# A change to a kernel

A Trainium2 kernel in raw Bass. Each change is traced through the code before it is run; then its result is given, and at the end why.

## The inputs

From the reference program:

~~~python
kernel_name = 'mk_flamingo_gated_d1_seqx_r4_157ac0'
~~~

The reference program's inputs, by name, type and shape:

~~~text
x: float32 [32, 128, 512]
ctx_2048: float32 [32, 128, 512]
g_xattn: float32 [1]
g_ffn: float32 [1]
L0_xattn_Wq: float32 [512, 512]
L0_xattn_bq: float32 [512]
L0_xattn_Wk: float32 [512, 512]
L0_xattn_bk: float32 [512]
L0_xattn_Wv: float32 [512, 512]
L0_xattn_bv: float32 [512]
L0_xattn_Wo: float32 [512, 512]
L0_xattn_bo: float32 [512]
L0_ffn_weight: float32 [512, 512]
L0_ffn_bias: float32 [512]
L0_ffn_x_tensor_scale: float32 []
~~~

## The kernel

This version passes the check below. Parts that the changes do not touch are left out, as marked.

~~~python
from contextlib import ExitStack
import concourse.bass as bass
from concourse import mybir
F32 = mybir.dt.float32
F32R = mybir.dt.float32r
BF16 = mybir.dt.bfloat16
I32 = mybir.dt.int32
ALU = mybir.AluOpType
ACT = mybir.ActivationFunctionType
AX_X = mybir.AxisListType.X
UNROLL = 4
EPS = 1e-5
EXPONENT = 0x7F800000
F8_MAX, F4_MAX = 448.0, 6.0
MASKED = -1e30
class Tile:
    def __init__(self, n, k):
        self.n, self.k = n, k
    def __sub__(self, d):
        return Tile(self.n, self.k - d)
    def __add__(self, d):
        return Tile(self.n, self.k + d)
    def done(self, each=1, ring=1):
        at = (self.k // ring + 1) * each
        return at if self.n is None else self.n * (UNROLL // ring * each) + at
    def link(self, each, j):
        return self.done(each) - (each - j)
    def index(self):
        return self.k if self.n is None else self.n * UNROLL + self.k
def build(nc, x, ctx_in, g_xattn, g_ffn, Wq, bq, Wk, bk, Wv, bv, Wo, bo, Wf, bf, x_scale, out):
    NT, P, D = x.shape
    H, HD = 16, 32
    KC = D // P
    QD = 32
    NQ = P // QD
    NPI = 4
    PAIR = 2 * H
    BLK = 16
    NB = D // BLK
    LAST = NT + 2
    LOOP0 = 6
    LOOPS = (NT - 2 - LOOP0) // UNROLL
    LOOP1 = LOOP0 + UNROLL * LOOPS
    LN, QS = 5, 8
    T0 = Tile(None, 0)
    def valid(t):
        return t.n is not None or 0 <= t.k < NT
    def wait(eng, sem, t, each=1, ring=1):
        if valid(t):
            eng.wait_ge(sem, t.done(each, ring))
    with ExitStack() as stack:
        def sb(name, shape, dt=F32):
            return stack.enter_context(nc.sbuf_tensor(name, shape, dt))
        def sem(name):
            return stack.enter_context(nc.semaphore(name))
# ... lines 56 to 64 left out
        bvB = sb("bvB", [P, D])
        gbo = sb("gbo", [P, D])
        gbf = sb("gbf", [P, D])
        braw = sb("braw", [P, 2, D])
        half = sb("half", [P, 1])
        g2 = sb("g2", [P, 2])
        tg = sb("tg", [P, 2])
# ... lines 72 to 82 left out
        QA = sb("QA", [P, 2, D])
        KA = sb("KA", [P, D])
        KBD = sb("KBD", [P, NQ, D])
        vN = sb("vN", [P, 2, D])
        v_dram = nc.dram_tensor("v_scratch", [2, P, D], F32, kind="Internal").ap()
        VV = sb("VV", [P, 2, D])
# ... lines 89 to 91 left out
        PT = sb("PT", [P, D])
        PBD = sb("PBD", [P, NQ, D])
# ... lines 94 to 111 left out
        ln2 = sb("ln2", [P, 16])
        blk = sb("blk", [P, 8, NB])
        bhi = [oTh, oTl]
        wraw = [sb("wraw0", [P, KC, D]), sb("wraw1", [P, KC, D]), KBD, PBD]
        wraw.append(wraw[0])
        wblk = braw[:, :, :].rearrange("p a (i b) -> p (a i) b", b=KC * NB)
        banks = [stack.enter_context(nc.psum_tensor(f"bank{b}", [P, D], F32)) for b in range(8)]
        b_Wo, b_cT, b_Q, b_K, b_V, b_S, b_PV, b_oT = banks
        b_xT, b_F = b_oT, b_K
        b_dT = b_cT[:, 0:D // 2].bitcast(BF16)
        W_BANK = [0, 1, 2, 3, 4, 5, 6, 0, 5, 6, 0, 5, 0, 6, 0, 6]
        def bank_free(m):
            return max([n + 1 for n in range(m) if W_BANK[n] == W_BANK[m]], default=0)
        x_in = [sem("x_in0"), sem("x_in1")]
        c_in = [sem("c_in0"), sem("c_in1")]
        v_out = [sem("v_out0"), sem("v_out1")]
        v_in = [sem("v_in0"), sem("v_in1")]
        stored = [sem("stored0"), sem("stored1")]
        const_in, w_in, wz = sem("const_in"), [sem(f"w_in{i}") for i in range(5)], sem("wz")
        set_pool, set_dve, set_act, set_pe = sem("set_pool"), sem("set_dve"), sem("set_act"), sem("set_pe")
        set_hi, set_lo, wq_dve, wq_pool = sem("set_hi"), sem("set_lo"), sem("wq_dve"), sem("wq_pool")
        set_wf, kbd_zero, pbd_zero = sem("set_wf"), sem("kbd_zero"), sem("pbd_zero")
        ln1_dve, ln1_ag, ln1_pow, xhat_ok, xb_ok = sem("ln1_dve"), sem("ln1_ag"), sem("ln1_pow"), sem("xhat_ok"), sem("xb_ok")
        xT_mm, xT_hi, xT_lo = sem("xT_mm"), sem("xT_hi"), sem("xT_lo")
        cT_mm, cT_hi, cT_lo = sem("cT_mm"), sem("cT_hi"), sem("cT_lo")
        Q_mm, K_mm, V_mm = sem("Q_mm"), sem("K_mm"), sem("V_mm")
        QA_ok, KA_ok, KBD_ok, vN_ok, vraw_ok = sem("QA_ok"), sem("KA_ok"), sem("KBD_ok"), sem("vN_ok"), sem("vraw_ok")
# ... lines 139 to 141 left out
        Wo_mm, x1_ok, x1b_ok = sem("Wo_mm"), sem("x1_ok"), sem("x1b_ok")
# ... lines 143 to 146 left out
        fs_ok, out_ok = sem("fs_ok"), sem("out_ok")
        def blocks(ap):
            return ap.rearrange("p (b k) -> p b k", k=BLK)
        def per_block(ap, nb=NB):
            return ap.unsqueeze(2).to_broadcast([P, nb, BLK])
        def groups(ap):
            return ap.rearrange("p (b g) -> p b g", g=PAIR)
        def per_group(ap):
            return ap.unsqueeze(2).to_broadcast([P, H, PAIR])
        def by_head(ap):
            return ap.rearrange("p (h d) -> p h d", d=HD)
        def by_token(ap):
            return ap.rearrange("p (v h) -> p h v", h=H)
        def steps(eng, step, setup=()):
            for s in range(LOOP0):
                step(Tile(None, s))
                if s < len(setup):
                    setup[s]()
            with eng.Fori(0, LOOPS) as n:
                for u in range(UNROLL):
                    step(Tile(n, LOOP0 + u))
            for s in range(LOOP1, LAST + 1):
                step(Tile(None, s))
        block = stack.enter_context(nc.Block())
        @block.sync
        def _(sp):
            def load_w(i, w):
                sp.dma_start(wraw[i][:, :, :], w.rearrange("(a p) k -> p a k", p=P)).then_inc(w_in[i], 16)
            def dram_row(t):
                return t.index() if t.n is None else sp.snap(t.index())
            def load_x(t):
                src = x[dram_row(t), :, :]
                wait(sp, xhat_ok, t - 2)
                wait(sp, xb_ok, t - 2)
                sp.dma_start(xin[:, t.k % 2, :], src).then_inc(x_in[t.k % 2], 16)
            def load_c(t):
                src = ctx_in[dram_row(t), :, :]
                wait(sp, cT_mm, t - 2)
                sp.dma_start(cin[:, t.k % 2, :], src).then_inc(c_in[t.k % 2], 16)
            load_x(T0)
            load_w(0, Wq)
            load_c(T0)
            load_w(1, Wk)
            load_w(2, Wv)
            load_x(T0 + 1)
            load_c(T0 + 1)
            load_w(3, Wo)
            sp.wait_ge(set_pe, KC)
            load_w(4, Wf)
            def step(s):
                if valid(s + 2):
                    load_x(s + 2)
                if valid(s):
                    wait(sp, PV_mm, s - 2)
                if valid(s + 2):
                    load_c(s + 2)
                t = s
                if valid(t):
                    slot = t.k % 2
                    wait(sp, v_in[slot], t - 2, 16, 2)
                    sp.wait_ge(vN_ok, t.done())
                    sp.dma_start(v_dram[slot], vN[:, slot, :]).then_inc(v_out[slot], 16)
                    sp.wait_ge(v_out[slot], t.done(16, 2))
                    sp.dma_start(VV[:, slot, :].rearrange("p (q d) -> p q d", d=HD),
                                 v_dram[slot].rearrange("(q m) (g d) -> (m g) q d", m=2 * NQ, g=H))\
                        .then_inc(v_in[slot], 16)
                t = s - 3
                if valid(t):
                    dst = out[dram_row(t), :, :]
                    sp.wait_ge(out_ok, t.done())
                    sp.dma_start(dst, obuf[:, t.k % 2, :]).then_inc(stored[t.k % 2], 16)
            steps(sp, step)
            for slot in range(2):
                sp.wait_ge(stored[slot], 16 * (NT // 2))
        @block.gpsimd
        def _(pool):
# ... lines 223 to 228 left out
            pool.tensor_copy(ident16[:, :], ident[:, :]).then_inc(set_pool, 1)
            def first_rsqrt(t, stats, chain, signal):
                pool.wait_ge(chain, t.link(LN, 2))
                pool.tensor_tensor(stats[:, 9:10], stats[:, 8:9], half[:, :], ALU.pow).then_inc(signal, 1)
            def residual(t):
                wait(pool, x1_ok, t - 4)
                if t.n is None and t.k == 0:
                    pool.wait_ge(set_dve, 2)
                pool.tensor_tensor(xb[:, t.k % 4, :], xin[:, t.k % 2, :], gbo[:, :], ALU.add).then_inc(xb_ok, 1)
            def wait_normalise(t):
                pool.wait_ge(ln1_dve, t.done(LN))
                wait(pool, xT_mm, t - 2)
            def normalise(t):
                pool.tensor_scalar(xhat[:, t.k % 2, :], xin[:, t.k % 2, :], ln1[:, 11:12], ln1[:, 12:13],
                                   ALU.add, ALU.mult).then_inc(xhat_ok, 1)
            def step(s):
                t = s + 1
                if valid(t):
                    first_rsqrt(t, ln1, ln1_dve, ln1_pow)
                    residual(t)
                    wait_normalise(t)
                t = s - 3
                if valid(t):
                    pool.wait_ge(sq_ok, t.done())
                    wait(pool, xdq_ok, t - 1)
                    pool.tensor_tensor(rq[:, :], sq[:, :], cq[:, :], ALU.subtract).then_inc(rq_ok, 1)
                t = s + 1
                if valid(t):
                    normalise(t)
                t = s - 1
                if valid(t):
                    pool.wait_ge(rec_ok, t.done())
                    wait(pool, PT_ok, t - 1)
                    pool.tensor_tensor(groups(pn[:, :]), groups(pe_[:, :]), per_group(srec[:, :]),
                                       ALU.mult).then_inc(pn_ok, 1)
                t = s - 2
                if valid(t):
                    first_rsqrt(t, ln2, ln2_dve, ln2_pow)
                    wait(pool, out_ok, t - 2)
                    pool.tensor_tensor(x1b[:, t.k % 2, :], x1[:, :], gbf[:, :], ALU.add).then_inc(x1b_ok, 1)
                t = s
                if valid(t):
                    pool.wait_ge(vraw_ok, t.done())
                    if t.n is None and t.k == 0:
                        pool.wait_ge(const_in, 16 * 8)
                    pool.tensor_tensor(vN[:, t.k % 2, :], vN[:, t.k % 2, :], bvB[:, :], ALU.add).then_inc(vN_ok, 1)
                t = s - 3
                if valid(t):
                    pool.wait_ge(fs_ok, t.done())
                    wait(pool, stored[t.k % 2], t - 2, 16, 2)
                    pool.tensor_tensor(obuf[:, t.k % 2, :], fs[:, :], x1b[:, t.k % 2, :], ALU.add)\
                        .then_inc(out_ok, 1)
                t = s - 2
                if valid(t):
                    pool.wait_ge(blk_ok, t.done(QS))
                    wait(pool, sq_ok, t - 1)
                    pool.tensor_tensor(blocks(yq[:, :]), blocks(xh2[:, :]), per_block(blk[:, 7, :]),
                                       ALU.mult).then_inc(y_ok, 1)
                t = s + 1
                if valid(t):
                    low_ctx(t)
            def low_ctx(t):
                pool.wait_ge(cT_hi, t.done(2))
                pool.tensor_tensor(cTl[:, :], cTf[:, :], cTh[:, :].bitcast(F32), ALU.subtract).then_inc(cT_lo, 1)
            def behind_step0():
                pool.wait_ge(set_pe, 4 * KC)
                pool.memset(PBD[:, :, :], 0.0).then_inc(pbd_zero, 1)
                pool.wait_ge(wq_dve, 2)
                pool.partition_all_reduce(wst[:, 1:2], wst[:, 0:1], P, bass.bass_isa.ReduceOp.max)\
                    .then_inc(wq_pool, 1)
            first_rsqrt(T0, ln1, ln1_dve, ln1_pow)
            wait_normalise(T0)
            normalise(T0)
            residual(T0)
            low_ctx(T0)
            pool.wait_ge(set_pe, 3 * KC)
            pool.memset(KBD[:, :, :], 0.0).then_inc(kbd_zero, 1)
            steps(pool, step, [behind_step0])
        @block.scalar
        def _(act):
            for b, src in enumerate((bq, bk)):
                act.dma_start(braw[0:QD + 1:QD, b, :], src.unsqueeze(0).to_broadcast([2, D])).then_inc(const_in, 16)
            for dst, src, n in ((g2[:, 0:1], g_xattn, 1), (g2[:, 1:2], g_ffn, 1), (gbo[:, :], bo, D),
                                (gbf[:, :], bf, D), (bvB[:, :], bv, D)):
                act.dma_start(dst, src.unsqueeze(0).to_broadcast([P, n])).then_inc(const_in, 16)
            act.dma_start(ts[:, :], x_scale.to_broadcast([P, 1])).then_inc(const_in, 16)
            def high(i):
                for k in range(KC):
                    m = KC * i + k
                    act.wait_ge(set_pe, m + 1)
                    act.activation(WTh[i][:, k, :], banks[W_BANK[m]][:, :], ACT.Copy).then_inc(set_hi, 1)
            def high_x(t):
                act.wait_ge(xT_mm, t.done())
                wait(act, Q_mm, t - 1)
                act.activation(xTh[:, :], b_xT[:, :], ACT.Copy).then_inc(xT_hi, 1)
            def high_ctx(t):
                act.wait_ge(cT_mm, t.done())
                wait(act, V_mm, t - 1)
                act.activation(cTh[:, :], b_cT[:, :], ACT.Copy).then_inc(cT_hi, 1)
                wait(act, cT_lo, t - 1)
                act.activation(cTf[:, :], b_cT[:, :], ACT.Copy).then_inc(cT_hi, 1)
            def weight_f():
                for part in range(2):
                    act.wait_ge(set_pe, 4 * KC + part + 1)
                    act.activation(WfT[:, 2 * part:2 * part + 2, :].rearrange("p a n -> p (a n)"),
                                   b_Wo[:, :].bitcast(BF16), ACT.Copy).then_inc(set_wf, 1)
            def step(s):
                t = s - 2
                if valid(t):
                    act.wait_ge(oT_mm, t.done())
                    wait(act, Wo_mm, t - 1)
                    act.activation(oTh[:, :], b_oT[:, :], ACT.Copy).then_inc(oT_hi, 1)
                t = s - 1
                if valid(t):
                    act.wait_ge(sx_ok, t.done())
                    wait(act, pn_ok, t - 1)
                    act.activation(pe_[:, :], sx[:, :], ACT.Exp).then_inc(exp_ok, 1)
                t = s - 3
                if valid(t):
                    act.wait_ge(dT_mm, t.done())
                    wait(act, F_mm, t - 1)
                    act.activation(xdT[:, :], b_dT, ACT.Copy).then_inc(xdT_ok, 1)
                if valid(s + 1):
                    high_x(s + 1)
                t = s - 1
                if valid(t):
                    act.wait_ge(PT_ok, t.done())
                    wait(act, PV_mm, t - 1)
                    if t.n is None and t.k == 0:
                        act.wait_ge(pbd_zero, 1)
                    for c in range(NQ):
                        q = slice(QD * c, QD * c + QD)
                        last = act.activation(PBD[q, c, :], PT[q, :], ACT.Copy)
                    last.then_inc(PBD_ok, 1)
                t = s - 2
                if valid(t):
                    act.wait_ge(ln2_std, t.done())
                    wait(act, y_ok, t - 1)
                    act.activation(xh2[:, :], x1[:, :], ACT.Identity, bias=ln2[:, 11:12],
                                   scale=ln2[:, 12:13]).then_inc(xh2_ok, 1)
                t = s
                if valid(t):
                    act.wait_ge(V_mm, t.done())
                    wait(act, v_out[t.k % 2], t - 2, 16, 2)
                    act.activation(vN[:, t.k % 2, :], b_V[:, :], ACT.Copy).then_inc(vraw_ok, 1)
                t = s - 3
                if valid(t):
                    act.wait_ge(F_mm, t.done())
                    wait(act, out_ok, t - 1)
                    act.activation(fs[:, :], b_F[:, :], ACT.Copy, scale=oscale[:, :]).then_inc(fs_ok, 1)
                if valid(s + 1):
                    high_ctx(s + 1)
                t = s
                if valid(t):
                    act.wait_ge(KA_ok, t.done())
                    wait(act, S_mm, t - 1)
                    if t.n is None and t.k == 0:
                        act.wait_ge(kbd_zero, 1)
                    for j in range(NQ):
                        q = slice(QD * j, QD * j + QD)
                        last = act.activation(KBD[q, j, :], KA[q, :], ACT.Copy)
                    last.then_inc(KBD_ok, 1)
            high(0)
            act.wait_ge(const_in, 16 * 8)
            act.activation(tg[:, :], g2[:, :], ACT.Tanh).then_inc(set_act, 1)
            act.wait_ge(set_dve, 1)
            for b in range(2):
                act.activation(bias[b][0:1, :], braw[0:1, b, :], ACT.Copy).then_inc(set_act, 1)
                act.activation(bhi[b][QD:QD + 1, :], braw[QD:QD + 1, b, :], ACT.Copy).then_inc(set_act, 1)
            high_x(T0)
            high(1)
            high_ctx(T0)
            high(2)
            steps(act, step, [lambda: high(3), lambda: None, weight_f])
        @block.vector
        def _(dve):
            made = [0]
            def chain(ins):
                made[0] += 1
                ins.then_inc(wz, 1)
                dve.wait_ge(wz, made[0])
            def link(ins, signal, t, each, j):
                ins.then_inc(signal, 1)
                dve.wait_ge(signal, t.link(each, j))
            for z in (maskA[:, :], maskB[:, :]):
                dve.memset(z, 0.0)
# ... lines 415 to 417 left out
            for row, r in ((0, 0), (QD, 1)):
                dve.memset(maskA[row:row + 1, :].rearrange("p (c r h) -> p c r h", r=2, h=H)[:, :, r, :], 1.0)
                last = dve.memset(maskB[row:row + 1, :].rearrange("p (b r g) -> p b r g", r=2, g=H)[:, :, 1 - r, :],
                                  MASKED)
            last.then_inc(set_dve, 1)
            def biases():
                dve.wait_ge(set_act, 1)
                dve.tensor_scalar(gbf[:, :], gbf[:, :], tg[:, 1:2], None, ALU.mult)
                dve.tensor_scalar(gbo[:, :], gbo[:, :], tg[:, 0:1], None, ALU.mult).then_inc(set_dve, 1)
                for b in range(2):
                    dve.wait_ge(set_act, 3 + 2 * b)
                    dve.tensor_tensor(bias[b][QD:QD + 1, :], braw[QD:QD + 1, b, :], bhi[b][QD:QD + 1, :].bitcast(F32),
                                      ALU.subtract).then_inc(set_dve, 1)
                chain(dve.tensor_scalar(k6[:, 1:2], ts[:, :], F4_MAX, None, ALU.mult))
                chain(dve.reciprocal(k6[:, 0:1], k6[:, 1:2]))
            def low(i):
                for k in range(KC):
                    m = KC * i + k
                    dve.wait_ge(set_hi, m + 1)
                    dve.tensor_tensor(WTl[i][:, k, :], banks[W_BANK[m]][:, :], WTh[i][:, k, :].bitcast(F32),
                                      ALU.subtract).then_inc(set_lo, 1)
            wf = wraw[4][:, :, :].rearrange("p a k -> p (a k)")
            wy = wraw[1][:, :, :].rearrange("p a k -> p (a k)")
            wdq = wf.bitcast(BF16)[:, 0:KC * D]
            def wb(i):
                return wblk[:, i, :]
            def weight_scales():
                dve.wait_ge(w_in[4], 16)
                chain(dve.tensor_reduce(wb(0), blocks(wf), AX_X, ALU.max, apply_absolute_value=True))
                dve.tensor_reduce(wst[:, 0:1], wb(0), AX_X, ALU.max).then_inc(wq_dve, 2)
                dve.wait_ge(wq_pool, 1)
                chain(dve.tensor_scalar(wst[:, 2:3], wst[:, 1:2], 1.0 / (F8_MAX * F4_MAX), None, ALU.mult))
                chain(dve.tensor_scalar(wst[:, 3:4], wst[:, 2:3], F4_MAX, None, ALU.mult))
                chain(dve.reciprocal(wst[:, 4:5], wst[:, 3:4]))
                chain(dve.tensor_tensor(wst[:, 5:6], wst[:, 2:3], ts[:, :], ALU.mult))
                chain(dve.tensor_tensor(oscale[:, :], wst[:, 5:6], tg[:, 1:2], ALU.mult))
                chain(dve.tensor_scalar(wb(1), wb(0), wst[:, 4:5], F8_MAX, ALU.mult, ALU.min))
                chain(dve.tensor_scalar(wb(2).bitcast(I32), wb(1).bitcast(I32), EXPONENT, None, ALU.bitwise_and))
                chain(dve.tensor_scalar(wb(3), wb(2), 2.0 ** -6, 1.5 * 2.0 ** 20, ALU.max, ALU.mult))
                chain(dve.tensor_tensor(wb(4), wb(1), wb(3), ALU.add))
                chain(dve.tensor_tensor(wb(5), wb(4), wb(3), ALU.subtract))
                chain(dve.tensor_scalar(wb(6), wb(5), 2.0 ** -9, wst[:, 2:3], ALU.max, ALU.mult))
                chain(dve.reciprocal(wb(7), wb(6)))
            def weight_values():
                nw = KC * NB
                chain(dve.tensor_tensor(blocks(wy), blocks(wf), per_block(wb(7), nw), ALU.mult))
                chain(dve.tensor_scalar(wf.bitcast(I32), wy.bitcast(I32), EXPONENT, None, ALU.bitwise_and))
                chain(dve.tensor_scalar(wf, wf, 1.0, 1.5 * 2.0 ** 22, ALU.max, ALU.mult))
                chain(dve.scalar_tensor_tensor(out=wy, in0=wy, scalar=-F4_MAX, in1=wf, op0=ALU.max, op1=ALU.add))
                chain(dve.tensor_tensor(wy, wy, wf, ALU.subtract))
                dve.scalar_tensor_tensor(out=blocks(wdq), in0=blocks(wy), scalar=F4_MAX, in1=per_block(wb(5), nw),
                                         op0=ALU.min, op1=ALU.mult).then_inc(wq_dve, 1)
            def aggregate(t, w, links, ag):
                dve.wait_ge(links, t.link(LN, 1))
                dve.memset(w[:, 14:15], 0.0)
                dve.bn_aggr(w[:, 6:8], w[:, 0:6]).then_inc(ag, 1)
            def variance(t, w, links, ag):
                dve.wait_ge(ag, t.done())
                dve.tensor_scalar(w[:, 8:9], w[:, 7:8], EPS, None, ALU.add).then_inc(links, 1)
            def newton(t, w, links, power, mean):
                dve.wait_ge(power, t.done())
                dve.scalar_tensor_tensor(out=w[:, 10:11], in0=w[:, 9:10], scalar=w[:, 8:9], in1=w[:, 9:10],
                                         op0=ALU.mult, op1=ALU.mult).then_inc(links, 1)
                mean()
                dve.wait_ge(links, t.link(LN, 3))
                link(dve.tensor_scalar(w[:, 13:14], w[:, 10:11], -0.5, 1.5, ALU.mult, ALU.add), links, t, LN, 4)
                dve.tensor_tensor(w[:, 12:13], w[:, 9:10], w[:, 13:14], ALU.mult).then_inc(links, 1)
            def ln1_stats(t):
                dve.wait_ge(x_in[t.k % 2], t.done(16, 2))
                wait(dve, xhat_ok, t - 1)
                dve.bn_stats(ln1[:, 0:6], xin[:, t.k % 2, :]).then_inc(ln1_dve, 1)
            def ln1_aggregate(t):
                aggregate(t, ln1, ln1_dve, ln1_ag)
            def ln1_variance(t):
                variance(t, ln1, ln1_dve, ln1_ag)
            def ln1_scale(t):
                newton(t, ln1, ln1_dve, ln1_pow,
                       lambda: dve.tensor_scalar(ln1[:, 11:12], ln1[:, 6:7], -1.0, None, ALU.mult))
            def low_x(t):
                dve.wait_ge(xT_hi, t.done())
                wait(dve, Q_mm, t - 1)
                dve.tensor_tensor(xTl[:, :], b_xT[:, :], xTh[:, :].bitcast(F32), ALU.subtract).then_inc(xT_lo, 1)
            def step(s):
                t = s - 2
                if valid(t):
# ... lines 503 to 579 left out
                if valid(t):
                    dve.wait_ge(x1_ok, t.done())
                    dve.bn_stats(ln2[:, 0:6], x1[:, :]).then_inc(ln2_dve, 1)
                    aggregate(t, ln2, ln2_dve, ln2_ag)
# ... lines 584 to 587 left out
                if valid(t):
                    newton(t, ln2, ln2_dve, ln2_pow,
                           lambda: dve.scalar_tensor_tensor(out=ln2[:, 15:16], in0=ln2[:, 6:7], scalar=-1.0,
                                                            in1=ln2[:, 9:10], op0=ALU.mult, op1=ALU.mult))
                    dve.tensor_tensor(ln2[:, 11:12], ln2[:, 15:16], ln2[:, 13:14], ALU.mult).then_inc(ln2_std, 1)
                t = s - 2
                if valid(t):
                    def b(i):
                        return blk[:, i, :]
# ... lines 597 to 606 left out
                    link(dve.tensor_scalar(b(6), b(5), 2.0 ** -9, ts[:, :], ALU.max, ALU.mult), blk_ok, t, QS, 7)
                    wait(dve, y_ok, t - 1)
                    dve.reciprocal(b(7), b(6)).then_inc(blk_ok, 1)
            ln1_stats(T0)
            ln1_aggregate(T0)
            ln1_variance(T0)
            low(0)
            ln1_scale(T0)
            biases()
            low_x(T0)
            low(1)
            low(2)
            def behind_step0():
                low(3)
                weight_scales()
            steps(dve, step, [behind_step0, weight_values])
        @block.tensor
        def _(pe):
            def weight(i):
                pe.wait_ge(w_in[i], 16)
                for k in range(KC):
                    m = KC * i + k
                    if bank_free(m):
                        pe.wait_ge(set_lo, bank_free(m))
                    for a in range(KC):
                        last = pe.transpose(banks[W_BANK[m]][:, P * a:P * a + P], wraw[i][:, a, P * k:P * k + P],
                                            ident[:, :])
                    last.then_inc(set_pe, 1)
            def weight_f():
                wdq = wraw[4][:, :, :].rearrange("p a k -> p (a k)").bitcast(BF16)[:, 0:KC * D]\
                    .rearrange("p (a k) -> p a k", a=KC)
                pe.wait_ge(wq_dve, 3)
                pe.wait_ge(x1_ok, T0.done())
                for part in range(2):
                    if part:
                        pe.wait_ge(set_wf, 1)
                    for k in range(2):
                        for a in range(KC):
                            at, row = D * k + P * a, P * (2 * part + k)
                            last = pe.transpose(b_Wo[:, :].bitcast(BF16)[:, at:at + P], wdq[:, a, row:row + P],
                                                ident16[:, :])
                    last.then_inc(set_pe, 1)
            def transpose_x(t):
                pe.wait_ge(xhat_ok, t.done())
                if valid(t - 3):
                    pe.wait_ge(oT_lo, (t - 3).done())
                else:
                    wait(pe, xT_lo, t - 1)
                for k in range(KC):
                    last = pe.transpose(b_xT[:, P * k:P * k + P], xhat[:, t.k % 2, P * k:P * k + P], ident[:, :])
                last.then_inc(xT_mm, 1)
            def transpose_ctx(t):
                pe.wait_ge(c_in[t.k % 2], t.done(16, 2))
                if valid(t - 4):
                    pe.wait_ge(xdT_ok, (t - 4).done())
                elif valid(t - 1):
                    pe.wait_ge(cT_hi, (t - 1).done(2))
                else:
                    pe.wait_ge(set_lo, 2)
                for k in range(KC):
                    last = pe.transpose(b_cT[:, P * k:P * k + P], cin[:, t.k % 2, P * k:P * k + P], ident[:, :])
                last.then_inc(cT_mm, 1)
            def project(bank, hi, lo, i, signal, b=None):
                if b is not None:
                    pe.matmul(bank[:, :], onesR[:, :], b[:, :], start=True, stop=False)
                for k in range(KC):
                    h_, l_ = hi[:, P * k:P * k + P], lo[:, P * k:P * k + P]
                    pe.matmul(bank[:, :], h_, WTh[i][:, k, :], start=(b is None and k == 0), stop=False)
                    pe.matmul(bank[:, :], h_, WTl[i][:, k, :], start=False, stop=False)
                    last = pe.matmul(bank[:, :], l_, WTh[i][:, k, :], start=False, stop=(k == KC - 1))
                last.then_inc(signal, 1)
            def step(s):
                t = s
                if valid(t):
                    if t.n is None and t.k == 0:
                        pe.wait_ge(set_dve, 4)
                        pe.wait_ge(set_act, 5)
                        pe.wait_ge(set_lo, KC)
                    pe.wait_ge(xT_lo, t.done())
                    wait(pe, QA_ok, t - 1)
                    project(b_Q, xTh, xTl, 0, Q_mm, bias[0])
                t = s - 1
                if valid(t):
# ... lines 690 to 693 left out
                    else:
                        pe.wait_ge(set_dve, 1)
                        pe.wait_ge(set_lo, 3 * KC)
                    pe.matmul(b_S[:, :], maskA[:, :], maskB[:, :], start=True, stop=False, skip_group_check=True)
                    for pair in range(NPI * NQ):
                        pi, c = pair // NQ, pair % NQ
                        cols = slice(PAIR * pair, PAIR * pair + PAIR)
                        last = pe.matmul(b_S[QD * c:QD * c + QD, P * pi:P * pi + P], QA[:, t.k % 2, cols],
                                         KBD[:, :, cols], start=False, stop=(pair == NPI * NQ - 1),
                                         skip_group_check=True)
                    last.then_inc(S_mm, 1)
                t = s - 2
                if valid(t):
# ... lines 707 to 711 left out
                    for k in range(KC):
                        last = pe.transpose(b_oT[:, P * k:P * k + P], oN[:, P * k:P * k + P], ident[:, :])
                    last.then_inc(oT_mm, 1)
                t = s
                if valid(t):
                    if t.n is None and t.k == 0:
                        pe.wait_ge(set_lo, 2 * KC)
                    pe.wait_ge(cT_lo, t.done())
                    if valid(t - 4):
                        pe.wait_ge(fs_ok, (t - 4).done())
                    else:
                        wait(pe, KA_ok, t - 1)
                    project(b_K, cTh, cTl, 1, K_mm, bias[1])
                t = s - 2
                if valid(t):
                    pe.wait_ge(oT_lo, t.done())
                    if t.n is None and t.k == 0:
                        pe.wait_ge(set_lo, 4 * KC)
                    elif t.n is None and t.k == 1:
                        pe.wait_ge(set_wf, 2)
                    else:
                        pe.wait_ge(x1_ok, (t - 1).done())
                    project(b_Wo, oTh, oTl, 3, Wo_mm)
                t = s - 3
                if valid(t):
# ... lines 737 to 740 left out
                        pe.wait_ge(xdT_ok, (t - 1).done())
                    for k in range(KC):
                        last = pe.transpose(b_dT[:, P * k:P * k + P], xdq[:, P * k:P * k + P], ident16[:, :])
                    last.then_inc(dT_mm, 1)
                if valid(s + 1):
                    transpose_x(s + 1)
                t = s
                if valid(t):
                    if t.n is None and t.k == 0:
                        pe.wait_ge(set_lo, 3 * KC)
                    wait(pe, vraw_ok, t - 1)
                    project(b_V, cTh, cTl, 2, V_mm)
                t = s - 3
                if valid(t):
                    pe.wait_ge(xdT_ok, t.done())
                    if valid(t + 3):
                        pe.wait_ge(KA_ok, (t + 3).done())
                    else:
                        pe.wait_ge(fs_ok, (t - 1).done())
                    for k in range(KC):
                        last = pe.matmul(b_F[:, :], xdT[:, P * k:P * k + P], WfT[:, k, :], start=(k == 0),
                                         stop=(k == KC - 1))
                    last.then_inc(F_mm, 1)
                if valid(s + 1):
                    transpose_ctx(s + 1)
                t = s - 1
                if valid(t):
# ... lines 768 to 773 left out
                    for pi in range(NPI):
                        for j in range(NQ):
                            q, b = NPI * j + pi, NQ * pi + j
                            last = pe.matmul(b_PV[QD * j:QD * j + QD, P * pi:P * pi + P],
                                             VV[:, t.k % 2, HD * q:HD * q + HD], PBD[:, :, PAIR * b:PAIR * b + PAIR],
                                             start=(pi == 0), stop=True, skip_group_check=True)
                    last.then_inc(PV_mm, 1)
            pe.wait_ge(set_pool, 4)
            weight(0)
            transpose_x(T0)
            weight(1)
            transpose_ctx(T0)
            weight(2)
            steps(pe, step, [lambda: weight(3), lambda: None, weight_f])
_INS = ["x", "ctx_2048", "g_xattn", "g_ffn", "L0_xattn_Wq", "L0_xattn_bq", "L0_xattn_Wk", "L0_xattn_bk",
        "L0_xattn_Wv", "L0_xattn_bv", "L0_xattn_Wo", "L0_xattn_bo", "L0_ffn_weight", "L0_ffn_bias",
        "L0_ffn_x_tensor_scale"]
def kernel(**inputs):
    import numpy as _np
    import concourse.bacc as _bacc
# ... lines 794 to 797 left out
    for name in _INS:
# ... lines 799 to 802 left out
        args.append(nc.dram_tensor(f"in_{name}", a.shape, _mybir.dt.from_np(a.dtype), kind="ExternalInput").ap())
    shape = arrays["in_x"].shape
    args.append(nc.dram_tensor("out", shape, _mybir.dt.from_np(_np.dtype("float32")), kind="ExternalOutput").ap())
# ... lines 806 to 809 left out
~~~

## The check

Each version is built for the chip and then run in the instruction-level simulator with its race detector on. The run must end, and the outputs must be finite and agree with the reference within bounds. A version can fail by a data race, a semaphore race, a deadlock, NaN or inf, wrong values, a read of memory that it has not written, or a refusal by the build. The simulator fills memory that was never written with NaN and refuses most reads of bytes that still belong to an earlier tile.

## Change 1, to the kernel above

~~~diff
--- before.py
+++ after.py
@@ -115,9 +115,15 @@
         wraw = [sb("wraw0", [P, KC, D]), sb("wraw1", [P, KC, D]), KBD, PBD]
         wraw.append(wraw[0])
         wblk = braw[:, :, :].rearrange("p a (i b) -> p (a i) b", b=KC * NB)
+        wf = wraw[4][:, :, :].rearrange("p a k -> p (a k)")
+        wy = wraw[1][:, :, :].rearrange("p a k -> p (a k)")
+        wdq = wf.bitcast(BF16)[:, 0:KC * D]
+        def wb(i):
+            return wblk[:, i, :]
         banks = [stack.enter_context(nc.psum_tensor(f"bank{b}", [P, D], F32)) for b in range(8)]
         b_Wo, b_cT, b_Q, b_K, b_V, b_S, b_PV, b_oT = banks
         b_xT, b_F = b_oT, b_K
+        WF_BANK = [b_K, b_Wo]
         b_dT = b_cT[:, 0:D // 2].bitcast(BF16)
         W_BANK = [0, 1, 2, 3, 4, 5, 6, 0, 5, 6, 0, 5, 0, 6, 0, 6]
         def bank_free(m):
@@ -127,7 +133,8 @@
         v_out = [sem("v_out0"), sem("v_out1")]
         v_in = [sem("v_in0"), sem("v_in1")]
         stored = [sem("stored0"), sem("stored1")]
-        const_in, w_in, wz = sem("const_in"), [sem(f"w_in{i}") for i in range(5)], sem("wz")
+        const_in, gbo_in, bv_in, gbf_in = sem("const_in"), sem("gbo_in"), sem("bv_in"), sem("gbf_in")
+        w_in, wz = [sem(f"w_in{i}") for i in range(5)], sem("wz")
         set_pool, set_dve, set_act, set_pe = sem("set_pool"), sem("set_dve"), sem("set_act"), sem("set_pe")
         set_hi, set_lo, wq_dve, wq_pool = sem("set_hi"), sem("set_lo"), sem("wq_dve"), sem("wq_pool")
         set_wf, kbd_zero, pbd_zero = sem("set_wf"), sem("kbd_zero"), sem("pbd_zero")
@@ -183,14 +190,19 @@
                 src = ctx_in[dram_row(t), :, :]
                 wait(sp, cT_mm, t - 2)
                 sp.dma_start(cin[:, t.k % 2, :], src).then_inc(c_in[t.k % 2], 16)
+            def load_rows(dst, src, signal):
+                sp.dma_start(dst[:, :], src.unsqueeze(0).to_broadcast([P, D])).then_inc(signal, 16)
             load_x(T0)
             load_w(0, Wq)
             load_c(T0)
             load_w(1, Wk)
             load_w(2, Wv)
+            load_rows(gbo, bo, gbo_in)
             load_x(T0 + 1)
+            load_rows(bvB, bv, bv_in)
             load_c(T0 + 1)
             load_w(3, Wo)
+            load_rows(gbf, bf, gbf_in)
             sp.wait_ge(set_pe, KC)
             load_w(4, Wf)
             def step(s):
@@ -233,7 +245,7 @@
             def residual(t):
                 wait(pool, x1_ok, t - 4)
                 if t.n is None and t.k == 0:
-                    pool.wait_ge(set_dve, 2)
+                    pool.wait_ge(set_dve, 4)
                 pool.tensor_tensor(xb[:, t.k % 4, :], xin[:, t.k % 2, :], gbo[:, :], ALU.add).then_inc(xb_ok, 1)
             def wait_normalise(t):
                 pool.wait_ge(ln1_dve, t.done(LN))
@@ -265,12 +277,14 @@
                 if valid(t):
                     first_rsqrt(t, ln2, ln2_dve, ln2_pow)
                     wait(pool, out_ok, t - 2)
+                    if t.n is None and t.k == 0:
+                        pool.wait_ge(set_dve, 5)
                     pool.tensor_tensor(x1b[:, t.k % 2, :], x1[:, :], gbf[:, :], ALU.add).then_inc(x1b_ok, 1)
                 t = s
                 if valid(t):
                     pool.wait_ge(vraw_ok, t.done())
                     if t.n is None and t.k == 0:
-                        pool.wait_ge(const_in, 16 * 8)
+                        pool.wait_ge(bv_in, 16)
                     pool.tensor_tensor(vN[:, t.k % 2, :], vN[:, t.k % 2, :], bvB[:, :], ALU.add).then_inc(vN_ok, 1)
                 t = s - 3
                 if valid(t):
@@ -296,11 +310,13 @@
                 pool.wait_ge(wq_dve, 2)
                 pool.partition_all_reduce(wst[:, 1:2], wst[:, 0:1], P, bass.bass_isa.ReduceOp.max)\
                     .then_inc(wq_pool, 1)
+                pool.wait_ge(wq_dve, 3)
+                pool.tensor_tensor(blocks(wy), blocks(wf), per_block(wb(7), KC * NB), ALU.mult).then_inc(wq_pool, 1)
             first_rsqrt(T0, ln1, ln1_dve, ln1_pow)
             wait_normalise(T0)
             normalise(T0)
+            low_ctx(T0)
             residual(T0)
-            low_ctx(T0)
             pool.wait_ge(set_pe, 3 * KC)
             pool.memset(KBD[:, :, :], 0.0).then_inc(kbd_zero, 1)
             steps(pool, step, [behind_step0])
@@ -308,9 +324,8 @@
         def _(act):
             for b, src in enumerate((bq, bk)):
                 act.dma_start(braw[0:QD + 1:QD, b, :], src.unsqueeze(0).to_broadcast([2, D])).then_inc(const_in, 16)
-            for dst, src, n in ((g2[:, 0:1], g_xattn, 1), (g2[:, 1:2], g_ffn, 1), (gbo[:, :], bo, D),
-                                (gbf[:, :], bf, D), (bvB[:, :], bv, D)):
-                act.dma_start(dst, src.unsqueeze(0).to_broadcast([P, n])).then_inc(const_in, 16)
+            for dst, src in ((g2[:, 0:1], g_xattn), (g2[:, 1:2], g_ffn)):
+                act.dma_start(dst, src.unsqueeze(0).to_broadcast([P, 1])).then_inc(const_in, 16)
             act.dma_start(ts[:, :], x_scale.to_broadcast([P, 1])).then_inc(const_in, 16)
             def high(i):
                 for k in range(KC):
@@ -328,10 +343,10 @@
                 wait(act, cT_lo, t - 1)
                 act.activation(cTf[:, :], b_cT[:, :], ACT.Copy).then_inc(cT_hi, 1)
             def weight_f():
-                for part in range(2):
+                for part, bank in enumerate(WF_BANK):
                     act.wait_ge(set_pe, 4 * KC + part + 1)
                     act.activation(WfT[:, 2 * part:2 * part + 2, :].rearrange("p a n -> p (a n)"),
-                                   b_Wo[:, :].bitcast(BF16), ACT.Copy).then_inc(set_wf, 1)
+                                   bank[:, :].bitcast(BF16), ACT.Copy).then_inc(set_wf, 1)
             def step(s):
                 t = s - 2
                 if valid(t):
@@ -350,6 +365,8 @@
                     act.activation(xdT[:, :], b_dT, ACT.Copy).then_inc(xdT_ok, 1)
                 if valid(s + 1):
                     high_x(s + 1)
+                if s.n is None and s.k == 3:
+                    weight_f()
                 t = s - 1
                 if valid(t):
                     act.wait_ge(PT_ok, t.done())
@@ -388,18 +405,18 @@
                         q = slice(QD * j, QD * j + QD)
                         last = act.activation(KBD[q, j, :], KA[q, :], ACT.Copy)
                     last.then_inc(KBD_ok, 1)
+            high_x(T0)
             high(0)
-            act.wait_ge(const_in, 16 * 8)
+            act.wait_ge(const_in, 16 * 5)
             act.activation(tg[:, :], g2[:, :], ACT.Tanh).then_inc(set_act, 1)
             act.wait_ge(set_dve, 1)
             for b in range(2):
                 act.activation(bias[b][0:1, :], braw[0:1, b, :], ACT.Copy).then_inc(set_act, 1)
                 act.activation(bhi[b][QD:QD + 1, :], braw[QD:QD + 1, b, :], ACT.Copy).then_inc(set_act, 1)
-            high_x(T0)
             high(1)
             high_ctx(T0)
             high(2)
-            steps(act, step, [lambda: high(3), lambda: None, weight_f])
+            steps(act, step, [lambda: high(3)])
         @block.vector
         def _(dve):
             made = [0]
@@ -421,26 +438,22 @@
                                   MASKED)
             last.then_inc(set_dve, 1)
             def biases():
-                dve.wait_ge(set_act, 1)
-                dve.tensor_scalar(gbf[:, :], gbf[:, :], tg[:, 1:2], None, ALU.mult)
-                dve.tensor_scalar(gbo[:, :], gbo[:, :], tg[:, 0:1], None, ALU.mult).then_inc(set_dve, 1)
                 for b in range(2):
                     dve.wait_ge(set_act, 3 + 2 * b)
                     dve.tensor_tensor(bias[b][QD:QD + 1, :], braw[QD:QD + 1, b, :], bhi[b][QD:QD + 1, :].bitcast(F32),
                                       ALU.subtract).then_inc(set_dve, 1)
                 chain(dve.tensor_scalar(k6[:, 1:2], ts[:, :], F4_MAX, None, ALU.mult))
                 chain(dve.reciprocal(k6[:, 0:1], k6[:, 1:2]))
+            def gated(bias_rows, landed, gate):
+                dve.wait_ge(landed, 16)
+                dve.wait_ge(set_act, 1)
+                dve.tensor_scalar(bias_rows[:, :], bias_rows[:, :], gate, None, ALU.mult).then_inc(set_dve, 1)
             def low(i):
                 for k in range(KC):
                     m = KC * i + k
                     dve.wait_ge(set_hi, m + 1)
                     dve.tensor_tensor(WTl[i][:, k, :], banks[W_BANK[m]][:, :], WTh[i][:, k, :].bitcast(F32),
                                       ALU.subtract).then_inc(set_lo, 1)
-            wf = wraw[4][:, :, :].rearrange("p a k -> p (a k)")
-            wy = wraw[1][:, :, :].rearrange("p a k -> p (a k)")
-            wdq = wf.bitcast(BF16)[:, 0:KC * D]
-            def wb(i):
-                return wblk[:, i, :]
             def weight_scales():
                 dve.wait_ge(w_in[4], 16)
                 chain(dve.tensor_reduce(wb(0), blocks(wf), AX_X, ALU.max, apply_absolute_value=True))
@@ -457,15 +470,15 @@
                 chain(dve.tensor_tensor(wb(4), wb(1), wb(3), ALU.add))
                 chain(dve.tensor_tensor(wb(5), wb(4), wb(3), ALU.subtract))
                 chain(dve.tensor_scalar(wb(6), wb(5), 2.0 ** -9, wst[:, 2:3], ALU.max, ALU.mult))
-                chain(dve.reciprocal(wb(7), wb(6)))
+                dve.reciprocal(wb(7), wb(6)).then_inc(wq_dve, 1)
             def weight_values():
-                nw = KC * NB
-                chain(dve.tensor_tensor(blocks(wy), blocks(wf), per_block(wb(7), nw), ALU.mult))
+                dve.wait_ge(wq_pool, 2)
                 chain(dve.tensor_scalar(wf.bitcast(I32), wy.bitcast(I32), EXPONENT, None, ALU.bitwise_and))
                 chain(dve.tensor_scalar(wf, wf, 1.0, 1.5 * 2.0 ** 22, ALU.max, ALU.mult))
                 chain(dve.scalar_tensor_tensor(out=wy, in0=wy, scalar=-F4_MAX, in1=wf, op0=ALU.max, op1=ALU.add))
+            def weight_values_out():
                 chain(dve.tensor_tensor(wy, wy, wf, ALU.subtract))
-                dve.scalar_tensor_tensor(out=blocks(wdq), in0=blocks(wy), scalar=F4_MAX, in1=per_block(wb(5), nw),
+                dve.scalar_tensor_tensor(out=blocks(wdq), in0=blocks(wy), scalar=F4_MAX, in1=per_block(wb(5), KC * NB),
                                          op0=ALU.min, op1=ALU.mult).then_inc(wq_dve, 1)
             def aggregate(t, w, links, ag):
                 dve.wait_ge(links, t.link(LN, 1))
@@ -610,16 +623,18 @@
             ln1_stats(T0)
             ln1_aggregate(T0)
             ln1_variance(T0)
+            ln1_scale(T0)
+            low_x(T0)
             low(0)
-            ln1_scale(T0)
             biases()
-            low_x(T0)
             low(1)
+            gated(gbo, gbo_in, tg[:, 0:1])
             low(2)
             def behind_step0():
                 low(3)
+                gated(gbf, gbf_in, tg[:, 1:2])
                 weight_scales()
-            steps(dve, step, [behind_step0, weight_values])
+            steps(dve, step, [behind_step0, weight_values, weight_values_out])
         @block.tensor
         def _(pe):
             def weight(i):
@@ -633,17 +648,17 @@
                                             ident[:, :])
                     last.then_inc(set_pe, 1)
             def weight_f():
-                wdq = wraw[4][:, :, :].rearrange("p a k -> p (a k)").bitcast(BF16)[:, 0:KC * D]\
-                    .rearrange("p (a k) -> p a k", a=KC)
-                pe.wait_ge(wq_dve, 3)
-                pe.wait_ge(x1_ok, T0.done())
-                for part in range(2):
-                    if part:
-                        pe.wait_ge(set_wf, 1)
+                rows = wdq.rearrange("p (a k) -> p a k", a=KC)
+                pe.wait_ge(wq_dve, 4)
+                for part, bank in enumerate(WF_BANK):
+                    if part == 0:
+                        pe.wait_ge(KA_ok, 4)
+                    else:
+                        pe.wait_ge(x1_ok, 2)
                     for k in range(2):
                         for a in range(KC):
                             at, row = D * k + P * a, P * (2 * part + k)
-                            last = pe.transpose(b_Wo[:, :].bitcast(BF16)[:, at:at + P], wdq[:, a, row:row + P],
+                            last = pe.transpose(bank[:, :].bitcast(BF16)[:, at:at + P], rows[:, a, row:row + P],
                                                 ident16[:, :])
                     last.then_inc(set_pe, 1)
             def transpose_x(t):
@@ -679,7 +694,7 @@
                 t = s
                 if valid(t):
                     if t.n is None and t.k == 0:
-                        pe.wait_ge(set_dve, 4)
+                        pe.wait_ge(set_dve, 3)
                         pe.wait_ge(set_act, 5)
                         pe.wait_ge(set_lo, KC)
                     pe.wait_ge(xT_lo, t.done())
@@ -715,6 +730,8 @@
                 t = s
                 if valid(t):
                     if t.n is None and t.k == 0:
+                        weight(1)
+                        transpose_ctx(t)
                         pe.wait_ge(set_lo, 2 * KC)
                     pe.wait_ge(cT_lo, t.done())
                     if valid(t - 4):
@@ -727,7 +744,7 @@
                     pe.wait_ge(oT_lo, t.done())
                     if t.n is None and t.k == 0:
                         pe.wait_ge(set_lo, 4 * KC)
-                    elif t.n is None and t.k == 1:
+                    elif t.n is None and t.k == 2:
                         pe.wait_ge(set_wf, 2)
                     else:
                         pe.wait_ge(x1_ok, (t - 1).done())
@@ -744,15 +761,20 @@
                     last.then_inc(dT_mm, 1)
                 if valid(s + 1):
                     transpose_x(s + 1)
+                if s.n is None and s.k == 3:
+                    weight_f()
                 t = s
                 if valid(t):
                     if t.n is None and t.k == 0:
+                        weight(2)
                         pe.wait_ge(set_lo, 3 * KC)
                     wait(pe, vraw_ok, t - 1)
                     project(b_V, cTh, cTl, 2, V_mm)
                 t = s - 3
                 if valid(t):
                     pe.wait_ge(xdT_ok, t.done())
+                    if t.n is None and t.k == 0:
+                        pe.wait_ge(set_wf, 2)
                     if valid(t + 3):
                         pe.wait_ge(KA_ok, (t + 3).done())
                     else:
@@ -779,12 +801,9 @@
                                              start=(pi == 0), stop=True, skip_group_check=True)
                     last.then_inc(PV_mm, 1)
             pe.wait_ge(set_pool, 4)
+            transpose_x(T0)
             weight(0)
-            transpose_x(T0)
-            weight(1)
-            transpose_ctx(T0)
-            weight(2)
-            steps(pe, step, [lambda: weight(3), lambda: None, weight_f])
+            steps(pe, step, [lambda: weight(3)])
 _INS = ["x", "ctx_2048", "g_xattn", "g_ffn", "L0_xattn_Wq", "L0_xattn_bq", "L0_xattn_Wk", "L0_xattn_bk",
         "L0_xattn_Wv", "L0_xattn_bv", "L0_xattn_Wo", "L0_xattn_bo", "L0_ffn_weight", "L0_ffn_bias",
         "L0_ffn_x_tensor_scale"]
~~~

### Trace

1. The hunks, in order.
- wf, wy, wdq and wb move to the outer scope, and `WF_BANK = [b_K, b_Wo]` (banks 3 and 0) is new.
- New semaphores are gbo_in, bv_in and gbf_in.
- sync: `load_rows` for gbo, bvB and gbf.
- gpsimd residual: set_dve 2 becomes 4. x1b gains a wait for set_dve 5. The bvB wait is now on bv_in.
- gpsimd behind_step0: a wait for wq_dve 3 and a multiply into wy, with wq_pool going to 2. In the prologue low_ctx(T0) goes before residual(T0).
- scalar: five const_in DMAs instead of eight, and the wait becomes 16*5. weight_f uses WF_BANK and moves into step 3. high_x(T0) goes first.
- vector: gbo and gbf scaling becomes `gated`. The wy multiply leaves, and weight_values is split. ln1_scale and low_x go before low(0).
- tensor: weight_f changes banks and waits and moves into step 3. set_dve 4 becomes 3. The Wo wait for set_wf moves to tile 2. weight(1) with transpose_ctx, and weight(2), move into step 0. F waits for set_wf. transpose_x(T0) goes before weight(0).

2. Is every gated bias counted correctly on set_dve? The mask memset gives 1, `biases` gives 2 and 3, gbo gives 4, and gbf gives 5. PE's `pe.wait_ge(set_dve, 3)` covers both bias rows, residual's 4 covers gbo, and x1b's 5 covers gbf. All five come from one engine in that order, so the values are unambiguous. It closes by the count.

3. const_in: two DMAs of bq and bk, two of g2, and one of ts make 5*16 = 80. `act.wait_ge(const_in, 16 * 5)` is the full sum. The Trainium skill's DMA page says that only the full increment means that all data has landed, and the full total is what is waited for. gbo_in, bv_in and gbf_in each serve one DMA. This closes.

4. The start, with KC = 4 (D = 512, P = 128). DVE runs ln1_stats, aggregate and variance. Pool's `first_rsqrt(T0...)` gives ln1_pow, and DVE's ln1_scale brings ln1_dve to 5. Pool's `normalise(T0)` brings xhat_ok to 1. PE's transpose_x(T0) waits for xhat_ok 1 and uses bank 7, which W_BANK does not name. ACT's high_x(T0) and then DVE's low_x(T0) give xT_lo 1. PE's weight(0) brings set_pe to 4, ACT's high(0) and DVE's low(0) bring set_lo to 4, and ACT's tanh and bias copies bring set_act to 5. The `biases` function brings set_dve to 3. So far every producer stands ahead of its consumer.

5. PE step(0): project Q has its waits met (set_dve 3, set_act 5, set_lo 4, xT_lo 1). Next comes `weight(1)`: m = 4..7 on banks 4, 5, 6 and 0, where only m = 7 waits, for set_lo 1. set_pe reaches 8. `transpose_ctx(t)` waits for c_in and set_lo 2. ACT's high(1) and DVE's low(1) bring set_lo to 8. ACT's high_ctx(T0) brings cT_hi to 2, and Pool's low_ctx(T0), now ahead of residual, gives cT_lo 1. Project K runs. Does the residual hold Pool for ever? DVE's `gated(gbo, gbo_in, ...)` follows low(1), so set_dve reaches 4 and residual(T0) ends.

6. Pool's next line in the prologue is `pool.wait_ge(set_pe, 3 * KC)`, that is set_pe >= 12, ahead of the KBD memset and of `steps(pool, step, ...)`. Who supplies 9 to 12? Only `weight(2)` does, by its four `last.then_inc(set_pe, 1)`. In the version before, weight(2) ran on PE ahead of `steps`. Now it stands in PE's step(0), under `t = s`, just before project V.

7. What lies on PE between project K of step 0 and weight(2)? The parts for s - 2 and s - 3 are invalid at s = 0. Then comes `if valid(s + 1): transpose_x(s + 1)`, which is transpose_x(Tile(None, 1)). Its first line is `pe.wait_ge(xhat_ok, t.done())`, with done() = (1 // 1 + 1) * 1 = 2. So PE needs xhat_ok 2 before it can reach weight(2).

8. Who raises xhat_ok to 2? `normalise` is the only increment, on Pool. The prologue calls it once, for T0. The call for tile 1 is in Pool's step(0), under `t = s + 1`, which comes after the KBD memset and its wait for set_pe 12. The chain is:
- PE at xhat_ok >= 2 (value 1) needs Pool's step(0).
- Pool at set_pe >= 12 (value 8) needs PE's weight(2), which is behind that PE wait.

Each engine runs its own stream, as the Trainium skill's architecture page states, so a wait holds all that follows it in that stream. PE's pull-ahead of weight loads does not pass a semaphore wait on the sequencer.

9. Could another path break the cycle? `weight(3)` and weight_f also increment set_pe, but both come later on PE. DVE stands in low(2), needing set_hi 9, from ACT's high(2), which needs set_pe 9. ACT and DVE are therefore held by the same missing weight(2), and neither increments xhat_ok or set_pe. Pool lines 223 to 228 are left out, but they precede the ident16 copy and cannot lie between the two waits. The cycle does not depend on timing.

10. The remaining places, briefly. Pool's write to wy (wraw[1]) follows set_pe 16, after weight(1) has read it, and the wq_dve 3 wait orders wb(7) and wf before the multiply. weight_values waits for wq_pool 2 before it overwrites wf. weight_f's bank 3 part waits for KA_ok 4, and F in step 3 waits for set_wf 2 before using bank 3. The bank 0 part waits for x1_ok 2, and Wo for tile 2 waits for set_wf 2. weight(2) on banks 5, 6, 0, 5 waits by bank_free for set_lo 6, 7, 8 and 9, and the last of these is fed by its own first tile through ACT and DVE. No second fault is seen here.

11. One fault stands, and it is met in step 0 on every schedule: PE waits for xhat_ok 2 while Pool waits for set_pe 12, each behind the other. Nothing before that point shows a race or an illegal operand. The forecast is a deadlock before any output is stored.

Verdict before the run: it deadlocks (chance of passing: 3 in 100).

### Result

The version deadlocked.

~~~text
DeadlockException: Deadlock detected!
simulate(): machine quiescent with 17 timeline(s) still parked — deadlock:
  core 0 I-1266: parked on SemWait { wait: SyncWait { sync_type: semaphore, id: 124, ant_name: Some("set_hi"), wait_mode: sem_ge_imm, wait_value: Some(9), wait_reg: None }, receive_overhead_ns: 7 }
  core 0 I-2588: parked on SemWait { wait: SyncWait { sync_type: semaphore, id: 134, ant_name: Some("xhat_ok"), wait_mode: sem_ge_imm, wait_value: Some(2), wait_reg: None }, receive_overhead_ns: 12 }
  core 0 I-295: parked on SemWait { wait: SyncWait { sync_type: semaphore, id: 123, ant_name: Some("set_pe"), wait_mode: sem_ge_imm, wait_value: Some(12), wait_reg: None }, receive_overhead_ns: 35 }
  core 0 I-717: parked on SemWait { wait: SyncWait { sync_type: semaphore, id: 123, ant_name: Some("set_pe"), wait_mode: sem_ge_imm, wait_value: Some(9), wait_reg: None }, receive_overhead_ns: 8 }
[cut]
~~~

## Trying a fix

Steps 6 to 9 found this cycle: xhat_ok 2 (I-2588) against set_pe 12 (I-295), with set_pe 9 (I-717) and set_hi 9 (I-1266) behind it. Since DVE's low(2) also precedes tile 1's statistics, moving only Pool's memset would not suffice; weight(2) must precede transpose_x(s + 1).

~~~diff
--- before.py
+++ after.py
@@ -760,4 +760,6 @@
                         last = pe.transpose(b_dT[:, P * k:P * k + P], xdq[:, P * k:P * k + P], ident16[:, :])
                     last.then_inc(dT_mm, 1)
+                if s.n is None and s.k == 0:
+                    weight(2)
                 if valid(s + 1):
                     transpose_x(s + 1)
@@ -767,5 +769,4 @@
                 if valid(t):
                     if t.n is None and t.k == 0:
-                        weight(2)
                         pe.wait_ge(set_lo, 3 * KC)
                     wait(pe, vraw_ok, t - 1)
~~~

After project K, weight(2) needs only w_in[2] and set_lo 6 to 9; ACT's high(2) and DVE's low(2) can supply the last. Banks 5, 6 and 0 are otherwise idle in step 0. set_pe 12 then frees Pool before PE waits for xhat_ok 2. The main risk is later: weight_f in step 3 waits for x1_ok 2, and the DVE lines that lead to it are left out. A pass is the likelier outcome. Chance of passing: 83 in 100.

The patched version passed the check.

The run confirms that the cycle is gone and that the later waits are met; it was not run on a chip. The patch cures the fault, giving up only `weight(2)`'s place directly before project V. By the printed waits, directly after `transpose_ctx(t)` would serve too (not run). "otherwise idle in step 0" is false: `weight(1)` uses banks 5, 6 and 0 there. The calls for tile 1's statistics are in left-out vector lines, but the printed vector prologue makes none of them, so they can only come after `low(2)`.

## Why change 1 failed

The deciding rule is in the code: the order of each queue and its waits. Before the change, `weight(2)` stood in the tensor engine's prologue, so its four increments of set_pe needed nothing from gpsimd's step 0. The Trainium skill's architecture page adds that each engine has its own instruction stream and synchronizes only through semaphores, so a chip would hang too (not run).

The trace in hindsight. The forecast was right. Steps 6 to 8 decided it, and the message confirms both waits; step 9's followers are confirmed as well. Step 9 placed the left-out lines 223 to 228 before the ident16 copy, as the printed kernel shows, so the finding did not rest on them. The checks of step 10 on the Wf banks and on wy are not settled by the failing run, in which the tensor engine parked in step 0 and gpsimd, ScalarE and VectorE in their prologues; that the patched version passes supports them in the simulator only.

To carry over. When a block that increments a semaphore moves later in one engine's stream, list the waits it now stands behind, and check that none of them needs, directly or through other engines, an instruction that itself stands behind a wait for that block's count.
